# A change to a kernel

A Trainium2 kernel in Tile. Each change is traced through the code before it is run; then its result is given, and at the end why.

## The inputs

The reference program's inputs, by name, type and shape:

~~~text
x: float32 [16, 128, 256]
ctx_512: float32 [16, 128, 128]
itok_BxS2xS_0_7: int32 [16, 128, 128]
L0_attn_Wq: float32 [256, 256]
L0_attn_bq: float32 [256]
L0_attn_Wk: float32 [256, 256]
L0_attn_bk: float32 [256]
L0_attn_Wv: float32 [256, 256]
L0_attn_bv: float32 [256]
L0_attn_Wo: float32 [256, 256]
L0_attn_bo: float32 [256]
L0_xattn_proj_in: float32 [8, 512, 256]
L0_xattn_proj_out: float32 [8, 256, 512]
L0_ffn_weight: float32 [256, 256]
~~~

## The kernel

This version passes the check below.

~~~python
from contextlib import ExitStack
import concourse.bass as bass
import concourse.tile as tile
from concourse import mybir
from concourse.bass import ts
from concourse.masks import make_identity
from concourse._compat import with_exitstack
F32 = mybir.dt.float32
BF16 = mybir.dt.bfloat16
I32 = mybir.dt.int32
AF = mybir.ActivationFunctionType
ALU = mybir.AluOpType
AX = mybir.AxisListType
P = 128
MASKED = -1e30
TAKEN = -3e38
MAGIC = 12582912.0
def view(ap, offset, dims):
    return bass.AP(ap.tensor, ap.offset + offset, [ap.ap[0], *dims])
@with_exitstack
def decoder_kernel(ctx: ExitStack, tc: tile.TileContext, i: dict, out: bass.AP):
    nc = tc.nc
    NB, S, D = 16, 128, 256
    NH, DH, TOPK = 16, 16, 32
    E, DFF = 8, 512
    TB = 2
    T = TB * S
    NT = NB // TB
    DC = D // P
    FC = DFF // P
    HC = NH // DC
    NQ = S // 16
    SCALE = 1.0 / (DH ** 0.5)
    const = ctx.enter_context(tc.tile_pool(name="const", bufs=1))
    wts = ctx.enter_context(tc.tile_pool(name="wts", bufs=1))
    b1 = ctx.enter_context(tc.tile_pool(name="b1", bufs=1))
    b2 = ctx.enter_context(tc.tile_pool(name="b2", bufs=2))
    b3 = ctx.enter_context(tc.tile_pool(name="b3", bufs=3))
    PS = bass.MemoryType.PSUM
    ps = ctx.enter_context(tc.tile_pool(name="ps", bufs=4, space=PS))
    psh = ctx.enter_context(tc.tile_pool(name="psh", bufs=2, space=PS))
    pso = ctx.enter_context(tc.tile_pool(name="pso", bufs=2, space=PS))
    def psum(name, dtype=F32):
        return ps.tile([P, 512], dtype, tag="ps", name=name)
    tc.keep_in_program_order(nc.scalar.preload_act_table_set("natural_log_exp_and_others"))
    def load(t):
        xT = b2.tile([P, DC, T], F32, tag="xT", name=f"xT{t}")
        nc.sync.dma_start(xT, i["xT"][:, ts(t, T)].rearrange("(c p) s -> p c s", p=P))
        x = b2.tile([P, TB, D], F32, tag="x", name=f"x{t}")
        nc.sync.dma_start(x, i["x"][ts(t, T), :].rearrange("(b p) d -> p b d", p=P))
        return xT, x
    def load_gates(t):
        w = b2.tile([P, TB, S], F32, tag="ctx", name=f"ctx{t}")
        nc.sync.dma_start(w, i["ctx_512"][ts(t, TB)].rearrange("b k s -> k b s"))
        n = b2.tile([P, TB, S], I32, tag="tok", name=f"tok{t}")
        nc.sync.dma_start(n, i["itok"][ts(t, TB)].rearrange("b k s -> k b s"))
        return w, n
    def weight(name):
        w = wts.tile([P, DC, D], F32, tag=name, name=name)
        nc.sync.dma_start(w, i[name].rearrange("(c p) o -> p c o", p=P))
        return w
    wqT, wkT = weight("WqT"), weight("WkT")
    loaded = load(0)
    wvT = weight("WvT")
    bq = const.tile([P, DC], F32, name="bq")
    bk = const.tile([P, DC], F32, name="bk")
    nc.scalar.dma_start(bq, i["bq"])
    nc.scalar.dma_start(bk, i["bk"])
    bv = const.tile([P, D], F32, name="bv")
    bo = const.tile([P, D], F32, name="bo")
    nc.scalar.dma_start(bv, i["bv"].partition_broadcast(P))
    nc.scalar.dma_start(bo, i["bo"].partition_broadcast(P))
    woT = weight("WoT")
    gates = load_gates(0)
    hada = wts.tile([P, P], F32, name="hada")
    nc.sync.dma_start(hada, i["hada"][0:P, 0:P])
    wf = weight("Wf")
    w_in = wts.tile([P, E, DC, DFF], F32, name="w_in")
    w_out = wts.tile([P, E, FC, D], F32, name="w_out")
    for e in range(E):
        nc.sync.dma_start(w_in[:, e], i["w_in"][e].rearrange("(c p) d -> p c d", p=P))
        nc.sync.dma_start(w_out[:, e], i["w_out"][e].rearrange("(c p) d -> p c d", p=P))
    ident = const.tile([P, P], F32, name="ident")
    make_identity(nc, ident)
    ident16 = const.tile([P, P], BF16, name="ident16")
    nc.vector.tensor_copy(ident16, ident)
    cm8 = const.tile([P, HC, 16], F32, name="cm8")
    nc.gpsimd.memset(cm8, 0.0)
    nc.gpsimd.affine_select(
        out=cm8, in_=cm8, compare_op=ALU.is_ge, fill=MASKED, base=0, pattern=[[-16, HC], [-1, 16]], channel_multiplier=1
    )
    nc.gpsimd.affine_select(
        out=cm8, in_=cm8, compare_op=ALU.is_ge, fill=0.0, base=0, pattern=[[-16, HC], [0, 16]], channel_multiplier=1
    )
    cmask = const.tile([P, 16], F32, name="cmask")
    nc.vector.tensor_reduce(cmask, cm8.rearrange("p h k -> p k h"), AX.X, ALU.add)
    def zeroed(shape, n, name):
        got = []
        for k in range(n):
            z = const.tile(shape, F32, name=f"{name}{k}")
            nc.any.memset(z, 0.0)
            got.append(z)
        return got
    qblks = zeroed([P, TB, NQ, HC, 16], 2, "qblk")
    vms = zeroed([P, NH, 64], 2 * TB, "vm")
    wks = zeroed([P, 768], 3, "wk")
    exs = zeroed([P, 768], 2, "ex")
    pTs = zeroed([P, HC, S], 2, "pT")
    def room(n):
        return 64 * n if n < 4 else 256 + 128 * (n - 4)
    def keys(n):
        return slice(room(n), room(n) + 16 * (n + 1))
    def layernorm(dst, src, name):
        mv = b2.tile([P, TB, 2], F32, tag="mv", name=f"mv_{name}")
        for b in range(TB):
            st = b2.tile([P, 6], F32, tag="st", name=f"st_{name}_{b}")
            nc.vector.bn_stats(st, src[:, b])
            nc.vector.bn_aggr(mv[:, b], st)
        var = b2.tile([P, TB], F32, tag="var", name=f"var_{name}")
        nc.gpsimd.tensor_scalar(var, mv[:, :, 1], 1e-5, None, ALU.add)
        rstd = b2.tile([P, TB], F32, tag="rstd", name=f"rstd_{name}")
        nc.scalar.activation(rstd, var, AF.Ln)
        nc.scalar.activation(rstd, rstd, AF.Exp, scale=-0.5)
        nc.gpsimd.tensor_tensor(var, var, rstd, ALU.mult)
        nc.gpsimd.tensor_tensor(var, var, rstd, ALU.mult)
        nc.gpsimd.tensor_scalar(var, var, -0.5, 1.5, ALU.mult, ALU.add)
        nc.gpsimd.tensor_tensor(rstd, rstd, var, ALU.mult)
        for b in range(TB):
            nc.vector.tensor_scalar(
                dst[:, b], src[:, b], mv[:, b, 0:1], rstd[:, b : b + 1], ALU.subtract, ALU.mult
            )
    def queries_keys(t, c, xT):
        pp = psum(f"pqk{t}_{c}").rearrange("p (w s) -> p w s", w=2)
        for j, w in enumerate((wqT, wkT)):
            for cc in range(DC):
                nc.tensor.matmul(
                    pp[:, j], w[:, cc, ts(c, P)], xT[:, cc], start=cc == 0, stop=cc == DC - 1
                )
        qT = b2.tile([P, TB, S], F32, tag="qT", name=f"qT{t}_{c}")
        nc.scalar.activation(
            qT, pp[:, 0].rearrange("p (b s) -> p b s", b=TB), AF.Identity, bias=bq[:, c : c + 1]
        )
        kT = b3.tile([P, TB, S], F32, tag="kT", name=f"kT{t}_{c}")
        nc.scalar.activation(
            kT, pp[:, 1].rearrange("p (b s) -> p b s", b=TB), AF.Identity, bias=bk[:, c : c + 1]
        )
        qblk = qblks[(t * DC + c) % len(qblks)]
        for h in range(HC):
            nc.sync.dma_start(
                qblk[ts(h, DH), :, :, h].rearrange("p b m q -> p (b m) q"),
                qT[ts(h, DH)].rearrange("p b (m q) -> p (b m) q", q=16),
            )
        return qblk, kT
    def values(t, xT, x):
        for b in range(TB):
            pv = psum(f"pv{t}_{b}")
            for c in range(DC):
                nc.tensor.matmul(pv[:, :D], xT[:, c, ts(b, S)], wvT[:, c], start=c == 0, stop=c == DC - 1)
            vm = vms[(t * TB + b) % len(vms)]
            nc.vector.tensor_tensor(
                view(vm, 0, [[256, 4], [80, 4], [1, DH]]),
                pv[:, :D].rearrange("p (g h d) -> p g h d", g=4, h=4),
                bv.rearrange("p (g h d) -> p g h d", g=4, h=4),
                ALU.add,
            )
            nc.gpsimd.tensor_tensor(x[:, b], x[:, b], bo, ALU.add)
    def attn_scores(n, qblk, kT, b):
        hi, lo = psum(f"psh{n}"), psum(f"psl{n}")
        for m in range(NQ):
            dst = hi[:, ts(m - 4, 128)] if m >= 4 else lo[:, ts(m, 64)]
            nc.tensor.matmul(
                dst, qblk[:, b, m].rearrange("p h q -> p (h q)"), kT[:, b, : 128 if m >= 4 else 64], start=True, stop=True
            )
        sc = b3.tile([P, 768], F32, tag="sc", name=f"sc{n}")
        nc.scalar.copy(sc[:, 256:768], hi)
        nc.scalar.copy(sc[:, 0:256], lo[:, :256])
        for start, step in ((0, 80), (320, 144)):
            d = view(sc, start, [[step, 4], [1, 16]])
            nc.gpsimd.tensor_tensor(d, d, cmask.unsqueeze(1).to_broadcast([P, 4, 16]), ALU.add)
        return sc
    def attn_weights(n, sc):
        wk, ex = wks[n % len(wks)], exs[n % len(exs)]
        m8 = b2.tile([P, NQ, TOPK], F32, tag="m8", name=f"m8{n}")
        nb = b2.tile([P, NQ], F32, tag="nb", name=f"nb{n}")
        z = b2.tile([P, NQ], F32, tag="z", name=f"z{n}")
        for r in range(TOPK // 8):
            left = wk if r else sc
            for m in range(0 if r == 0 else 2, NQ):
                nc.vector.max(m8[:, m, ts(r, 8)], left[:, keys(m)])
            if r == 0:
                nc.vector.tensor_scalar(nb, m8[:, :, 0], -SCALE, None, ALU.mult)
                for m in range(NQ):
                    nc.scalar.activation(
                        ex[:, keys(m)], sc[:, keys(m)], AF.Exp, bias=nb[:, m : m + 1], scale=SCALE,
                        accum_out=z[:, m : m + 1] if m < 2 else None,
                    )
            for m in range(2, NQ):
                nc.vector.match_replace(wk[:, keys(m)], m8[:, m, ts(r, 8)], left[:, keys(m)], TAKEN)
        d8 = b2.tile([P, NQ - 2, TOPK], F32, tag="d8", name=f"d8{n}")
        nc.gpsimd.tensor_tensor(
            d8, m8[:, 2:], m8[:, 2:, 0:1].to_broadcast([P, NQ - 2, TOPK]), ALU.subtract
        )
        nc.scalar.activation(d8, d8, AF.Exp, scale=SCALE)
        nc.vector.tensor_reduce(z[:, 2:], d8, AX.X, ALU.add)
        rz = b2.tile([P, NQ], F32, tag="rz", name=f"rz{n}")
        nc.vector.reciprocal(rz, z)
        for m in range(2, NQ):
            nc.vector.tensor_scalar(
                wk[:, keys(m)], wk[:, keys(m)], TAKEN, rz[:, m : m + 1], ALU.is_equal, ALU.mult
            )
        nc.gpsimd.tensor_tensor(
            wk[:, 0:128].rearrange("p (m k) -> p m k", m=2),
            ex[:, 0:128].rearrange("p (m k) -> p m k", m=2),
            rz[:, 0:2].unsqueeze(2).to_broadcast([P, 2, 64]),
            ALU.mult,
        )
        nc.gpsimd.tensor_tensor(wk[:, 128:768], wk[:, 128:768], ex[:, 128:768], ALU.mult)
        return wk
    def attn_apply(n, p, vm, oT, c, b):
        hi, lo = psum(f"pth{n}"), psum(f"ptl{n}")
        for m in range(4):
            nc.tensor.transpose(lo[0:64, ts(m, P)], p[:, room(m) : room(m) + 64], ident)
        for m in range(4, NQ):
            nc.tensor.transpose(hi[:, ts(m - 4, P)], p[:, room(m) : room(m) + 128], ident)
        pT = pTs[n % len(pTs)]
        nc.scalar.copy(
            view(pT[0:64], 0, [[16, 4], [S, HC], [1, 16]]),
            lo[0:64].rearrange("p (m h q) -> p m h q", m=4, h=HC),
        )
        nc.scalar.copy(
            view(pT, 64, [[16, 4], [S, HC], [1, 16]]), hi.rearrange("p (m h q) -> p m h q", m=4, h=HC)
        )
        av = psum(f"pav{n}")
        for k in range(4):
            for g in range(2):
                h = 4 * g + k
                nc.tensor.matmul(
                    av[ts(g, 64), :S], vm[:, c * HC + h], pT[:, h], start=k == 0, stop=k == 3
                )
        nc.scalar.copy(oT[:, c, ts(b, S)], av[:, :S])
    def attn_end(t, oT, x, at):
        r = b1.tile([P, TB, D], F32, tag="r", name=f"r1_{t}")
        py = psum(f"py{t}").rearrange("p (b d) -> p b d", b=TB)
        for b in range(TB):
            for c in range(DC):
                nc.tensor.matmul(py[:, b], oT[:, c, ts(b, S)], woT[:, c], start=c == 0, stop=c == DC - 1)
        nc.vector.tensor_tensor(r, py, x, ALU.add)
        x1 = b2.tile([P, TB, D], F32, tag="x1", name=f"x1_{t}")
        layernorm(x1, r, f"a{t}")
        x1T = b2.tile([P, DC, T], F32, tag="x1T", name=f"x1T{t}")
        pt = psum(f"px1{t}")
        for b in range(TB):
            for c in range(DC):
                nc.tensor.transpose(pt[:, ts(c * TB + b, P)], x1[:, b, ts(c, P)], ident)
        nc.scalar.copy(x1T.rearrange("p c s -> p (c s)"), pt)
        at.update(x1=x1, x1T=x1T)
    def token_gates(t, w, tok):
        tf = b1.tile([P, TB, S], F32, tag="tf", name=f"tf{t}")
        nc.gpsimd.tensor_copy(tf, tok)
        pg = psum(f"pg{t}")
        for b in range(TB):
            nc.tensor.transpose(pg[:, ts(b, S)], w[:, b], ident)
            nc.tensor.transpose(pg[:, ts(TB + b, S)], tf[:, b], ident)
        wt = b1.tile([P, 2, TB, S], F32, tag="wt", name=f"wt{t}")
        nc.scalar.copy(wt.rearrange("p a b s -> p (a b s)"), pg)
        gate = b2.tile([P, TB, E], F32, tag="gate", name=f"gate{t}")
        for b in range(TB):
            for e in range(E):
                junk = b2.tile([P, S], F32, tag="junk", name=f"junk{t}_{b}_{e}")
                nc.vector.scalar_tensor_tensor(
                    junk, wt[:, 1, b], float(e), wt[:, 0, b], ALU.is_equal, ALU.mult,
                    accum_out=gate[:, b, e : e + 1],
                )
        return gate
    def experts(t, x1, x1T, gate, at):
        acc = b2.tile([P, TB, D], F32, tag="acc", name=f"acc{t}")
        def down(e, hT):
            po = pso.tile([P, TB, D], F32, tag="po", name=f"po{t}_{e}")
            for b in range(TB):
                for f in range(FC):
                    nc.tensor.matmul(
                        po[:, b], hT[:, f, ts(b, S)], w_out[:, e, f], start=f == 0, stop=f == FC - 1
                    )
                nc.vector.scalar_tensor_tensor(
                    acc[:, b], po[:, b], gate[:, b, e : e + 1], (acc if e else x1)[:, b], ALU.mult, ALU.add
                )
        waiting = None
        for e in range(E):
            hT = b2.tile([P, FC, T], F32, tag="hT", name=f"hT{t}_{e}")
            for k in range(FC // 2):
                ph = psh.tile([P, 2, T], F32, tag="ph", name=f"ph{t}_{e}_{k}")
                for f in range(2):
                    for c in range(DC):
                        nc.tensor.matmul(
                            ph[:, f], w_in[:, e, c, ts(2 * k + f, P)], x1T[:, c], start=c == 0, stop=c == DC - 1
                        )
                nc.scalar.activation(hT[:, ts(k, 2)], ph, AF.Relu)
            if waiting:
                down(*waiting)
            waiting = (e, hT)
            yield HEAVY
        down(*waiting)
        at.update(acc=acc)
    wfT = wts.tile([P, DC, D], BF16, name="wfT")
    wfs = wts.tile([P, D], F32, name="wfs")
    def ternary():
        for c in range(DC):
            s = b2.tile([P, 1], F32, tag="ws", name=f"ws{c}")
            nc.vector.tensor_reduce(s, wf[:, c], AX.X, ALU.add, apply_absolute_value=True)
            nc.vector.tensor_scalar(s, s, 1.0 / D, 1e-5, ALU.mult, ALU.max)
            rs = b2.tile([P, 1], F32, tag="wrs", name=f"wrs{c}")
            nc.vector.reciprocal(rs, s)
            up = b1.tile([P, D], F32, tag="t1", name=f"wup{c}")
            nc.vector.tensor_scalar(up, wf[:, c], rs, 0.5, ALU.mult, ALU.is_gt)
            lo = b1.tile([P, D], F32, tag="t2", name=f"wlo{c}")
            nc.vector.tensor_scalar(lo, wf[:, c], rs, -0.5, ALU.mult, ALU.is_lt)
            tern = b1.tile([P, D], BF16, tag="tern", name=f"tern{c}")
            nc.vector.tensor_tensor(tern, up, lo, ALU.subtract)
            pt = psum(f"pwf{c}", BF16)
            for k in range(DC):
                nc.tensor.transpose(pt[:, ts(k, P)], tern[:, ts(k, P)], ident16)
            nc.scalar.copy(wfT[:, :, ts(c, P)], pt[:, :D].rearrange("p (c s) -> p c s", c=DC))
            pw = psum(f"pws{c}")
            nc.tensor.matmul(pw[:, :P], s.to_broadcast([P, P]), ident, start=True, stop=True)
            nc.scalar.copy(wfs[:, ts(c, P)], pw[:, :P])
    def ffn(t, acc):
        x2 = b1.tile([P, TB, D], F32, tag="x2", name=f"x2_{t}")
        layernorm(x2, acc, f"e{t}")
        sd = b1.tile([P, TB, DC, P], F32, tag="t1", name=f"sd{t}")
        for c, op in enumerate((ALU.add, ALU.subtract)):
            nc.gpsimd.tensor_tensor(sd[:, :, c], x2[:, :, 0:P], x2[:, :, P:D], op)
        yield LIGHT
        pt = psum(f"psd{t}")
        for b in range(TB):
            for c in range(DC):
                nc.tensor.transpose(pt[:, ts(b * DC + c, P)], sd[:, b, c], ident)
        sdT = b1.tile([P, TB, DC, P], F32, tag="t2", name=f"sdT{t}")
        nc.scalar.copy(sdT.rearrange("p b c s -> p (b c s)"), pt)
        px = psum(f"pxh{t}")
        for b in range(TB):
            for c in range(DC):
                nc.tensor.matmul(px[:, ts(b * DC + c, P)], sdT[:, b, c], hada, start=True, stop=True)
        xh = b1.tile([P, TB, D], F32, tag="xh", name=f"xh{t}")
        nc.scalar.copy(xh.rearrange("p b d -> p (b d)"), px)
        yield LIGHT
        s = b2.tile([P, TB], F32, tag="qs", name=f"qs{t}")
        nc.vector.tensor_reduce(s, xh, AX.X, ALU.max, apply_absolute_value=True)
        nc.vector.tensor_scalar(s, s, 1e-5, 1.0 / 7.0, ALU.max, ALU.mult)
        rs = b2.tile([P, TB], F32, tag="qrs", name=f"qrs{t}")
        nc.vector.reciprocal(rs, s)
        q = b1.tile([P, TB, D], F32, tag="t1", name=f"q{t}")
        for b in range(TB):
            nc.vector.tensor_scalar(q[:, b], xh[:, b], rs[:, b : b + 1], MAGIC, ALU.mult, ALU.add)
        nc.vector.tensor_scalar(q, q, MAGIC, 7.0, ALU.subtract, ALU.min)
        qi = b1.tile([P, TB, D], BF16, tag="qi", name=f"qi{t}")
        nc.vector.tensor_scalar(qi, q, -8.0, None, ALU.max)
        yield LIGHT
        pq = psum(f"pq{t}", BF16)
        for b in range(TB):
            for c in range(DC):
                nc.tensor.transpose(pq[:, ts(b * DC + c, P)], qi[:, b, ts(c, P)], ident16)
        qT = b1.tile([P, TB, DC, P], BF16, tag="qiT", name=f"qiT{t}")
        nc.scalar.copy(qT.rearrange("p b c s -> p (b c s)"), pq)
        pf = psum(f"pf{t}").rearrange("p (b d) -> p b d", b=TB)
        y = b1.tile([P, TB, D], F32, tag="t2", name=f"y{t}")
        for b in range(TB):
            for c in range(DC):
                nc.tensor.matmul(pf[:, b], qT[:, b, c], wfT[:, c], start=c == 0, stop=c == DC - 1)
            nc.vector.scalar_tensor_tensor(y[:, b], pf[:, b], s[:, b : b + 1], wfs, ALU.mult, ALU.mult)
        nc.gpsimd.tensor_tensor(x2, y, x2, ALU.add)
        yield LIGHT
        layernorm(y, x2, f"f{t}")
        nc.sync.dma_start(out[ts(t, T), :].rearrange("(b p) d -> p b d", p=P), y)
        yield LIGHT
    LIGHT, HEAVY = 1, 6
    STEPS = 5 * LIGHT + E * HEAVY
    def rest(t, at, gate_inputs):
        gate = token_gates(t, *gate_inputs)
        yield from experts(t, at["x1"], at["x1T"], gate, at)
        yield from ffn(t, at["acc"])
    PER_T = DC * TB
    UNITS = NT * PER_T
    LAG = 2
    inputs, qk, outs, scores = {0: loaded}, {}, {}, {}
    gate_inputs = {0: gates}
    def project(k):
        t, c = divmod(k, DC)
        if t == NT:
            return
        qk[k] = queries_keys(t, c, inputs[t][0])
        if c == 0:
            values(t, *inputs[t])
        if c == DC - 1 and t + 1 < NT:
            inputs[t + 1] = load(t + 1)
            gate_inputs[t + 1] = load_gates(t + 1)
    def score(u):
        if u < UNITS:
            scores[u] = attn_scores(u, *qk[u // TB], u % TB)
    def apply(u, p):
        t, (c, b) = u // PER_T, divmod(u % PER_T, TB)
        attn_apply(u, p, vms[(t * TB + b) % len(vms)], outs[t], c, b)
        if u % PER_T == PER_T - 1:
            at = {}
            attn_end(t, outs[t], inputs[t][1], at)
            todo.append(rest(t, at, gate_inputs[t]))
    def steps():
        while todo:
            yield from todo.pop(0)
    todo = []
    work = steps()
    project(0)
    score(0)
    last = None
    done = 0
    for u in range(UNITS):
        t, n = divmod(u, PER_T)
        if n == 0:
            outs[t] = b2.tile([P, DC, T], F32, tag="oT", name=f"oT{t}")
        if u % TB == 0:
            project(u // TB + 1)
        score(u + 1)
        p = attn_weights(u, scores.pop(u))
        if last:
            apply(*last)
        last = (u, p)
        if u == PER_T - 1:
            ternary()
        while done * PER_T < STEPS * (u + 1 - PER_T - LAG):
            done += next(work)
    apply(*last)
    for _ in work:
        pass
def kernel(**inputs):
    import numpy as np
    import concourse.bacc as bacc
    from concourse.bass_utils import run_bass_kernel_spmd
    a = {k: np.asarray(v) for k, v in inputs.items()}
    D, P_ = 256, 128
    x = a["x"].reshape(-1, D)
    h = np.array([[1.0]])
    while h.shape[0] < D:
        h = np.block([[h, h], [h, -h]])
    laid = {
        "x": x,
        "xT": x.T,
        "ctx_512": a["ctx_512"],
        "itok": a["itok_BxS2xS_0_7"],
        "WqT": a["L0_attn_Wq"].T,
        "WkT": a["L0_attn_Wk"].T,
        "WvT": a["L0_attn_Wv"].T,
        "WoT": a["L0_attn_Wo"].T,
        "bq": a["L0_attn_bq"].reshape(2, P_).T,
        "bk": a["L0_attn_bk"].reshape(2, P_).T,
        "bv": a["L0_attn_bv"],
        "bo": a["L0_attn_bo"],
        "w_in": a["L0_xattn_proj_in"].transpose(0, 2, 1),
        "w_out": a["L0_xattn_proj_out"].transpose(0, 2, 1),
        "Wf": a["L0_ffn_weight"],
        "hada": (h / np.sqrt(D)).astype(np.float32),
    }
    nc = bacc.Bacc("TRN2", target_bir_lowering=False, num_devices=1)
    arrays, args = {}, {}
    for name, v in laid.items():
        v = np.ascontiguousarray(v)
        arrays[f"in_{name}"] = v
        args[name] = nc.dram_tensor(f"in_{name}", v.shape, mybir.dt.from_np(v.dtype), kind="ExternalInput").ap()
    out = nc.dram_tensor("out_y", x.shape, F32, kind="ExternalOutput").ap()
    with tile.TileContext(nc) as tc:
        decoder_kernel(tc, args, out)
    r = run_bass_kernel_spmd(nc, [arrays], core_ids=[0])
    return r.results[0]["out_y"].reshape(a["x"].shape)
~~~

## The check

Each version is built for the chip and then run in the instruction-level simulator with its race detector on. The run must end, and the outputs must be finite and agree with the reference within bounds. A version can fail by a data race, a semaphore race, a deadlock, NaN or inf, wrong values, a read of memory that it has not written, or a refusal by the build. The simulator fills memory that was never written with NaN and refuses most reads of bytes that still belong to an earlier tile. Tile gives a tile its slot at its first write; tiles of one tag take their slots in the order in which the code first writes them, while other ready work may be reordered; a deadlock over slots is found when the kernel is built.

## Change 1, to the kernel above

~~~diff
--- before.py
+++ after.py
@@ -23,9 +23,11 @@
     NB, S, D = 16, 128, 256
     NH, DH, TOPK = 16, 16, 32
     E, DFF = 8, 512
-    TB = 2
+    SIZES = (1, 1, 2, 2, 2, 2, 2, 2, 2)
+    FIRST = [sum(SIZES[:t]) for t in range(len(SIZES))]
+    NT = len(SIZES)
+    TB = max(SIZES)
     T = TB * S
-    NT = NB // TB
     DC = D // P
     FC = DFF // P
     HC = NH // DC
@@ -43,47 +45,59 @@
     def psum(name, dtype=F32):
         return ps.tile([P, 512], dtype, tag="ps", name=name)
     tc.keep_in_program_order(nc.scalar.preload_act_table_set("natural_log_exp_and_others"))
-    def load(t):
+    def load(t, q):
+        n, toks = SIZES[t], slice(FIRST[t] * S, (FIRST[t] + SIZES[t]) * S)
         xT = b2.tile([P, DC, T], F32, tag="xT", name=f"xT{t}")
-        nc.sync.dma_start(xT, i["xT"][:, ts(t, T)].rearrange("(c p) s -> p c s", p=P))
-        x = b2.tile([P, TB, D], F32, tag="x", name=f"x{t}")
-        nc.sync.dma_start(x, i["x"][ts(t, T), :].rearrange("(b p) d -> p b d", p=P))
+        q.dma_start(xT[:, :, : n * S], i["xT"][:, toks].rearrange("(c p) s -> p c s", p=P))
+        x = b3.tile([P, TB, D], F32, tag="x", name=f"x{t}")
+        nc.sync.dma_start(x[:, :n], i["x"][toks, :].rearrange("(b p) d -> p b d", p=P))
         return xT, x
     def load_gates(t):
-        w = b2.tile([P, TB, S], F32, tag="ctx", name=f"ctx{t}")
-        nc.sync.dma_start(w, i["ctx_512"][ts(t, TB)].rearrange("b k s -> k b s"))
-        n = b2.tile([P, TB, S], I32, tag="tok", name=f"tok{t}")
-        nc.sync.dma_start(n, i["itok"][ts(t, TB)].rearrange("b k s -> k b s"))
-        return w, n
-    def weight(name):
+        n, bs = SIZES[t], slice(FIRST[t], FIRST[t] + SIZES[t])
+        w = b3.tile([P, TB, S], F32, tag="ctx", name=f"ctx{t}")
+        nc.sync.dma_start(w[:, :n], i["ctx_512"][bs].rearrange("b k s -> k b s"))
+        k = b3.tile([P, TB, S], I32, tag="tok", name=f"tok{t}")
+        nc.sync.dma_start(k[:, :n], i["itok"][bs].rearrange("b k s -> k b s"))
+        return w, k
+    def weight(name, loads):
         w = wts.tile([P, DC, D], F32, tag=name, name=name)
-        nc.sync.dma_start(w, i[name].rearrange("(c p) o -> p c o", p=P))
+        src = i[name].rearrange("(c p) o -> p c o", p=P)
+        for q, cols in loads:
+            q.dma_start(w[:, :, cols], src[:, :, cols])
         return w
-    wqT, wkT = weight("WqT"), weight("WkT")
-    loaded = load(0)
-    wvT = weight("WvT")
     bq = const.tile([P, DC], F32, name="bq")
     bk = const.tile([P, DC], F32, name="bk")
+    wqT = weight("WqT", [(nc.sync, ts(0, P))])
+    wkT = weight("WkT", [(nc.scalar, ts(0, P))])
     nc.scalar.dma_start(bq, i["bq"])
     nc.scalar.dma_start(bk, i["bk"])
+    loaded = load(0, nc.sync)
+    for w, name in ((wqT, "WqT"), (wkT, "WkT")):
+        nc.sync.dma_start(w[:, :, ts(1, P)], i[name].rearrange("(c p) o -> p c o", p=P)[:, :, ts(1, P)])
+    wvT = weight("WvT", [(nc.sync, slice(0, D))])
     bv = const.tile([P, D], F32, name="bv")
     bo = const.tile([P, D], F32, name="bo")
     nc.scalar.dma_start(bv, i["bv"].partition_broadcast(P))
     nc.scalar.dma_start(bo, i["bo"].partition_broadcast(P))
-    woT = weight("WoT")
-    gates = load_gates(0)
+    next_loaded = load(1, nc.sync)
+    woT = weight("WoT", [(nc.sync, slice(0, D))])
+    gates0 = load_gates(0)
     hada = wts.tile([P, P], F32, name="hada")
-    nc.sync.dma_start(hada, i["hada"][0:P, 0:P])
-    wf = weight("Wf")
+    wf = wts.tile([P, DC, D], F32, tag="Wf", name="Wf")
     w_in = wts.tile([P, E, DC, DFF], F32, name="w_in")
     w_out = wts.tile([P, E, FC, D], F32, name="w_out")
-    for e in range(E):
-        nc.sync.dma_start(w_in[:, e], i["w_in"][e].rearrange("(c p) d -> p c d", p=P))
-        nc.sync.dma_start(w_out[:, e], i["w_out"][e].rearrange("(c p) d -> p c d", p=P))
-    ident = const.tile([P, P], F32, name="ident")
-    make_identity(nc, ident)
-    ident16 = const.tile([P, P], BF16, name="ident16")
-    nc.vector.tensor_copy(ident16, ident)
+    def load_experts(es):
+        for e in es:
+            nc.sync.dma_start(w_in[:, e], i["w_in"][e].rearrange("(c p) d -> p c d", p=P))
+            nc.sync.dma_start(w_out[:, e], i["w_out"][e].rearrange("(c p) d -> p c d", p=P))
+    load_experts(range(0, 3))
+    hmask = const.tile([P, HC], F32, name="hmask")
+    nc.gpsimd.memset(hmask, 1.0)
+    for base, step in ((0, 1), (DH - 1, -1)):
+        nc.gpsimd.affine_select(
+            out=hmask, in_=hmask, compare_op=ALU.is_ge, fill=0.0, base=base, pattern=[[-DH * step, HC]],
+            channel_multiplier=step,
+        )
     cm8 = const.tile([P, HC, 16], F32, name="cm8")
     nc.gpsimd.memset(cm8, 0.0)
     nc.gpsimd.affine_select(
@@ -94,71 +108,89 @@
     )
     cmask = const.tile([P, 16], F32, name="cmask")
     nc.vector.tensor_reduce(cmask, cm8.rearrange("p h k -> p k h"), AX.X, ALU.add)
-    def zeroed(shape, n, name):
-        got = []
-        for k in range(n):
-            z = const.tile(shape, F32, name=f"{name}{k}")
-            nc.any.memset(z, 0.0)
-            got.append(z)
-        return got
-    qblks = zeroed([P, TB, NQ, HC, 16], 2, "qblk")
-    vms = zeroed([P, NH, 64], 2 * TB, "vm")
-    wks = zeroed([P, 768], 3, "wk")
-    exs = zeroed([P, 768], 2, "ex")
-    pTs = zeroed([P, HC, S], 2, "pT")
+    ident = const.tile([P, P], F32, name="ident")
+    make_identity(nc, ident)
+    ident16 = const.tile([P, P], BF16, name="ident16")
+    nc.gpsimd.tensor_copy(ident16, ident)
+    def buffers(shape, n, name):
+        return [const.tile(shape, F32, name=f"{name}{k}") for k in range(n)]
+    wks = buffers([P, 768], 3, "wk")
+    exs = buffers([P, 768], 2, "ex")
+    pTs = buffers([P, HC, S], 2, "pT")
+    vms = buffers([P, NH, 64], 4, "vm")
+    qblks = buffers([P, TB, NQ, HC, 16], 2, "qblk")
+    for eng, z in (
+        (nc.vector, wks[0]), (nc.scalar, exs[0]), (nc.gpsimd, vms[0]), (nc.gpsimd, wks[1]), (nc.gpsimd, exs[1]),
+        (nc.gpsimd, pTs[0]), (nc.gpsimd, vms[1]), (nc.gpsimd, pTs[1]), (nc.gpsimd, wks[2]),
+        (nc.gpsimd, qblks[0][:, 1]), (nc.gpsimd, qblks[1][:, 1]), (nc.gpsimd, vms[2]), (nc.gpsimd, vms[3]),
+    ):
+        if eng is nc.scalar:
+            eng.activation(z, wqT[:, 0, 0:1].to_broadcast(z.shape), AF.Copy, scale=0.0)
+        else:
+            eng.memset(z, 0.0)
     def room(n):
         return 64 * n if n < 4 else 256 + 128 * (n - 4)
     def keys(n):
         return slice(room(n), room(n) + 16 * (n + 1))
     def layernorm(dst, src, name):
+        n = src.shape[1]
         mv = b2.tile([P, TB, 2], F32, tag="mv", name=f"mv_{name}")
-        for b in range(TB):
+        for b in range(n):
             st = b2.tile([P, 6], F32, tag="st", name=f"st_{name}_{b}")
             nc.vector.bn_stats(st, src[:, b])
             nc.vector.bn_aggr(mv[:, b], st)
-        var = b2.tile([P, TB], F32, tag="var", name=f"var_{name}")
-        nc.gpsimd.tensor_scalar(var, mv[:, :, 1], 1e-5, None, ALU.add)
-        rstd = b2.tile([P, TB], F32, tag="rstd", name=f"rstd_{name}")
+        var = b2.tile([P, TB], F32, tag="var", name=f"var_{name}")[:, :n]
+        nc.gpsimd.tensor_scalar(var, mv[:, :n, 1], 1e-5, None, ALU.add)
+        rstd = b2.tile([P, TB], F32, tag="rstd", name=f"rstd_{name}")[:, :n]
         nc.scalar.activation(rstd, var, AF.Ln)
         nc.scalar.activation(rstd, rstd, AF.Exp, scale=-0.5)
         nc.gpsimd.tensor_tensor(var, var, rstd, ALU.mult)
         nc.gpsimd.tensor_tensor(var, var, rstd, ALU.mult)
         nc.gpsimd.tensor_scalar(var, var, -0.5, 1.5, ALU.mult, ALU.add)
         nc.gpsimd.tensor_tensor(rstd, rstd, var, ALU.mult)
-        for b in range(TB):
+        for b in range(n):
             nc.vector.tensor_scalar(
                 dst[:, b], src[:, b], mv[:, b, 0:1], rstd[:, b : b + 1], ALU.subtract, ALU.mult
             )
     def queries_keys(t, c, xT):
+        n = SIZES[t]
         pp = psum(f"pqk{t}_{c}").rearrange("p (w s) -> p w s", w=2)
         for j, w in enumerate((wqT, wkT)):
             for cc in range(DC):
                 nc.tensor.matmul(
-                    pp[:, j], w[:, cc, ts(c, P)], xT[:, cc], start=cc == 0, stop=cc == DC - 1
+                    pp[:, j, : n * S], w[:, cc, ts(c, P)], xT[:, cc, : n * S], start=cc == 0, stop=cc == DC - 1
                 )
-        qT = b2.tile([P, TB, S], F32, tag="qT", name=f"qT{t}_{c}")
+        kT = b3.tile([P, TB, S], F32, tag="kT", name=f"kT{t}_{c}")
+        qblk = qblks[(t * DC + c) % len(qblks)]
+        ins = None
+        if t == 0:
+            for h in range(HC):
+                nc.vector.tensor_scalar(
+                    qblk[:, 0, :, h], pp[:, 0, :S].rearrange("p (m q) -> p m q", q=16), bq[:, c : c + 1],
+                    hmask[:, h : h + 1], ALU.add, ALU.mult,
+                )
+        else:
+            qT = b2.tile([P, TB, S], F32, tag="qT", name=f"qT{t}_{c}")
+            nc.scalar.activation(
+                qT[:, :n], pp[:, 0, : n * S].rearrange("p (b s) -> p b s", b=n), AF.Identity, bias=bq[:, c : c + 1]
+            )
         nc.scalar.activation(
-            qT, pp[:, 0].rearrange("p (b s) -> p b s", b=TB), AF.Identity, bias=bq[:, c : c + 1]
+            kT[:, :n], pp[:, 1, : n * S].rearrange("p (b s) -> p b s", b=n), AF.Identity, bias=bk[:, c : c + 1]
         )
-        kT = b3.tile([P, TB, S], F32, tag="kT", name=f"kT{t}_{c}")
-        nc.scalar.activation(
-            kT, pp[:, 1].rearrange("p (b s) -> p b s", b=TB), AF.Identity, bias=bk[:, c : c + 1]
-        )
-        qblk = qblks[(t * DC + c) % len(qblks)]
-        for h in range(HC):
-            nc.sync.dma_start(
-                qblk[ts(h, DH), :, :, h].rearrange("p b m q -> p (b m) q"),
-                qT[ts(h, DH)].rearrange("p b (m q) -> p (b m) q", q=16),
-            )
-        return qblk, kT
+        if t:
+            for h in range(HC):
+                ins = nc.sync.dma_start(
+                    qblk[ts(h, DH), :n, :, h].rearrange("p b m q -> p (b m) q"),
+                    qT[ts(h, DH), :n].rearrange("p b (m q) -> p (b m) q", q=16),
+                )
+        return qblk, kT, ins
     def values(t, xT, x):
-        for b in range(TB):
+        for b in range(SIZES[t]):
             pv = psum(f"pv{t}_{b}")
             for c in range(DC):
                 nc.tensor.matmul(pv[:, :D], xT[:, c, ts(b, S)], wvT[:, c], start=c == 0, stop=c == DC - 1)
-            vm = vms[(t * TB + b) % len(vms)]
             nc.vector.tensor_tensor(
-                view(vm, 0, [[256, 4], [80, 4], [1, DH]]),
+                view(vms[(FIRST[t] + b) % len(vms)], 0, [[256, 4], [80, 4], [1, DH]]),
                 pv[:, :D].rearrange("p (g h d) -> p g h d", g=4, h=4),
                 bv.rearrange("p (g h d) -> p g h d", g=4, h=4),
                 ALU.add,
@@ -171,7 +203,7 @@
             nc.tensor.matmul(
                 dst, qblk[:, b, m].rearrange("p h q -> p (h q)"), kT[:, b, : 128 if m >= 4 else 64], start=True, stop=True
             )
-        sc = b3.tile([P, 768], F32, tag="sc", name=f"sc{n}")
+        sc = b2.tile([P, 768], F32, tag="sc", name=f"sc{n}")
         nc.scalar.copy(sc[:, 256:768], hi)
         nc.scalar.copy(sc[:, 0:256], lo[:, :256])
         for start, step in ((0, 80), (320, 144)):
@@ -196,6 +228,7 @@
                     )
             for m in range(2, NQ):
                 nc.vector.match_replace(wk[:, keys(m)], m8[:, m, ts(r, 8)], left[:, keys(m)], TAKEN)
+            yield
         d8 = b2.tile([P, NQ - 2, TOPK], F32, tag="d8", name=f"d8{n}")
         nc.gpsimd.tensor_tensor(
             d8, m8[:, 2:], m8[:, 2:, 0:1].to_broadcast([P, NQ - 2, TOPK]), ALU.subtract
@@ -215,8 +248,9 @@
             ALU.mult,
         )
         nc.gpsimd.tensor_tensor(wk[:, 128:768], wk[:, 128:768], ex[:, 128:768], ALU.mult)
-        return wk
-    def attn_apply(n, p, vm, oT, c, b):
+        yield
+    def attn_apply(n, vm, oT, c, b):
+        p = wks[n % len(wks)]
         hi, lo = psum(f"pth{n}"), psum(f"ptl{n}")
         for m in range(4):
             nc.tensor.transpose(lo[0:64, ts(m, P)], p[:, room(m) : room(m) + 64], ident)
@@ -238,52 +272,62 @@
                     av[ts(g, 64), :S], vm[:, c * HC + h], pT[:, h], start=k == 0, stop=k == 3
                 )
         nc.scalar.copy(oT[:, c, ts(b, S)], av[:, :S])
-    def attn_end(t, oT, x, at):
+    def attn_end(t, oT, x):
+        n = SIZES[t]
         r = b1.tile([P, TB, D], F32, tag="r", name=f"r1_{t}")
         py = psum(f"py{t}").rearrange("p (b d) -> p b d", b=TB)
-        for b in range(TB):
+        for b in range(n):
             for c in range(DC):
                 nc.tensor.matmul(py[:, b], oT[:, c, ts(b, S)], woT[:, c], start=c == 0, stop=c == DC - 1)
-        nc.vector.tensor_tensor(r, py, x, ALU.add)
+        nc.vector.tensor_tensor(r[:, :n], py[:, :n], x[:, :n], ALU.add)
         x1 = b2.tile([P, TB, D], F32, tag="x1", name=f"x1_{t}")
-        layernorm(x1, r, f"a{t}")
+        layernorm(x1[:, :n], r[:, :n], f"a{t}")
+        return x1
+    def transposed(t, x1):
+        n = SIZES[t]
         x1T = b2.tile([P, DC, T], F32, tag="x1T", name=f"x1T{t}")
-        pt = psum(f"px1{t}")
-        for b in range(TB):
-            for c in range(DC):
-                nc.tensor.transpose(pt[:, ts(c * TB + b, P)], x1[:, b, ts(c, P)], ident)
-        nc.scalar.copy(x1T.rearrange("p c s -> p (c s)"), pt)
-        at.update(x1=x1, x1T=x1T)
-    def token_gates(t, w, tok):
+        pt = psum(f"px1{t}").rearrange("p (c s) -> p c s", c=DC)
+        for b in range(n):
+            for c in range(DC):
+                nc.tensor.transpose(pt[:, c, ts(b, S)], x1[:, b, ts(c, P)], ident)
+        nc.scalar.copy(x1T[:, :, : n * S], pt[:, :, : n * S])
+        return x1T
+    gates = {}
+    def token_gates(t):
+        n, (w, tok) = SIZES[t], gate_inputs.pop(t)
         tf = b1.tile([P, TB, S], F32, tag="tf", name=f"tf{t}")
-        nc.gpsimd.tensor_copy(tf, tok)
-        pg = psum(f"pg{t}")
-        for b in range(TB):
-            nc.tensor.transpose(pg[:, ts(b, S)], w[:, b], ident)
-            nc.tensor.transpose(pg[:, ts(TB + b, S)], tf[:, b], ident)
+        nc.gpsimd.tensor_copy(tf[:, :n], tok[:, :n])
+        pg = psum(f"pg{t}").rearrange("p (a b s) -> p a b s", a=2, b=TB)
+        for b in range(n):
+            nc.tensor.transpose(pg[:, 0, b], w[:, b], ident)
+            nc.tensor.transpose(pg[:, 1, b], tf[:, b], ident)
         wt = b1.tile([P, 2, TB, S], F32, tag="wt", name=f"wt{t}")
-        nc.scalar.copy(wt.rearrange("p a b s -> p (a b s)"), pg)
-        gate = b2.tile([P, TB, E], F32, tag="gate", name=f"gate{t}")
-        for b in range(TB):
-            for e in range(E):
+        nc.scalar.copy(wt[:, :, :n], pg[:, :, :n])
+        gates[t] = gate = b2.tile([P, TB, E], F32, tag="gate", name=f"gate{t}")
+        yield
+        for e in range(E):
+            for b in range(n):
                 junk = b2.tile([P, S], F32, tag="junk", name=f"junk{t}_{b}_{e}")
                 nc.vector.scalar_tensor_tensor(
                     junk, wt[:, 1, b], float(e), wt[:, 0, b], ALU.is_equal, ALU.mult,
                     accum_out=gate[:, b, e : e + 1],
                 )
-        return gate
-    def experts(t, x1, x1T, gate, at):
-        acc = b2.tile([P, TB, D], F32, tag="acc", name=f"acc{t}")
+            if e % 2:
+                yield
+    def experts(t, x1, x1T, acc):
+        n = SIZES[t]
+        up_cost, down_cost = 0.2 + 0.8 * n, 1.8
         def down(e, hT):
             po = pso.tile([P, TB, D], F32, tag="po", name=f"po{t}_{e}")
-            for b in range(TB):
+            for b in range(n):
                 for f in range(FC):
                     nc.tensor.matmul(
                         po[:, b], hT[:, f, ts(b, S)], w_out[:, e, f], start=f == 0, stop=f == FC - 1
                     )
                 nc.vector.scalar_tensor_tensor(
-                    acc[:, b], po[:, b], gate[:, b, e : e + 1], (acc if e else x1)[:, b], ALU.mult, ALU.add
+                    acc[:, b], po[:, b], gates[t][:, b, e : e + 1], (acc if e else x1)[:, b], ALU.mult, ALU.add
                 )
+                yield down_cost
         waiting = None
         for e in range(E):
             hT = b2.tile([P, FC, T], F32, tag="hT", name=f"hT{t}_{e}")
@@ -292,18 +336,23 @@
                 for f in range(2):
                     for c in range(DC):
                         nc.tensor.matmul(
-                            ph[:, f], w_in[:, e, c, ts(2 * k + f, P)], x1T[:, c], start=c == 0, stop=c == DC - 1
+                            ph[:, f, : n * S], w_in[:, e, c, ts(2 * k + f, P)], x1T[:, c, : n * S],
+                            start=c == 0, stop=c == DC - 1,
                         )
-                nc.scalar.activation(hT[:, ts(k, 2)], ph, AF.Relu)
+                nc.scalar.activation(hT[:, ts(k, 2), : n * S], ph[:, :, : n * S], AF.Relu)
+                yield up_cost
             if waiting:
-                down(*waiting)
+                yield from down(*waiting)
             waiting = (e, hT)
-            yield HEAVY
-        down(*waiting)
-        at.update(acc=acc)
+            yield None
+        yield from down(*waiting)
+    def cost(n):
+        return E * (2 * (0.2 + 0.8 * n) + 1.8 * n)
     wfT = wts.tile([P, DC, D], BF16, name="wfT")
     wfs = wts.tile([P, D], F32, name="wfs")
     def ternary():
+        nc.sync.dma_start(hada, i["hada"][0:P, 0:P])
+        nc.sync.dma_start(wf, i["Wf"].rearrange("(c p) o -> p c o", p=P))
         for c in range(DC):
             s = b2.tile([P, 1], F32, tag="ws", name=f"ws{c}")
             nc.vector.tensor_reduce(s, wf[:, c], AX.X, ALU.add, apply_absolute_value=True)
@@ -323,111 +372,164 @@
             pw = psum(f"pws{c}")
             nc.tensor.matmul(pw[:, :P], s.to_broadcast([P, P]), ident, start=True, stop=True)
             nc.scalar.copy(wfs[:, ts(c, P)], pw[:, :P])
-    def ffn(t, acc):
-        x2 = b1.tile([P, TB, D], F32, tag="x2", name=f"x2_{t}")
-        layernorm(x2, acc, f"e{t}")
-        sd = b1.tile([P, TB, DC, P], F32, tag="t1", name=f"sd{t}")
+    def ffn(t, b0, n, acc, last, tiles):
+        tag = f"{t}_{b0}"
+        eng = nc.vector if last else nc.gpsimd
+        def tmp(name, tg, dtype=F32):
+            if name not in tiles:
+                tiles[name] = b1.tile([P, TB, D], dtype, tag=tg, name=f"{name}{t}")
+            return tiles[name][:, b0 : b0 + n]
+        x2 = tmp("x2", "x2")
+        layernorm(x2, acc[:, b0 : b0 + n], f"e{tag}")
+        sd = tmp("sd", "t1")
         for c, op in enumerate((ALU.add, ALU.subtract)):
-            nc.gpsimd.tensor_tensor(sd[:, :, c], x2[:, :, 0:P], x2[:, :, P:D], op)
-        yield LIGHT
-        pt = psum(f"psd{t}")
-        for b in range(TB):
-            for c in range(DC):
-                nc.tensor.transpose(pt[:, ts(b * DC + c, P)], sd[:, b, c], ident)
-        sdT = b1.tile([P, TB, DC, P], F32, tag="t2", name=f"sdT{t}")
-        nc.scalar.copy(sdT.rearrange("p b c s -> p (b c s)"), pt)
-        px = psum(f"pxh{t}")
-        for b in range(TB):
-            for c in range(DC):
-                nc.tensor.matmul(px[:, ts(b * DC + c, P)], sdT[:, b, c], hada, start=True, stop=True)
-        xh = b1.tile([P, TB, D], F32, tag="xh", name=f"xh{t}")
-        nc.scalar.copy(xh.rearrange("p b d -> p (b d)"), px)
-        yield LIGHT
-        s = b2.tile([P, TB], F32, tag="qs", name=f"qs{t}")
+            eng.tensor_tensor(sd[:, :, ts(c, P)], x2[:, :, 0:P], x2[:, :, P:D], op)
+        yield
+        pt = psum(f"psd{tag}").rearrange("p (b d) -> p b d", b=TB)
+        for b in range(n):
+            for c in range(DC):
+                nc.tensor.transpose(pt[:, b, ts(c, P)], sd[:, b, ts(c, P)], ident)
+        sdT = tmp("sdT", "t2")
+        nc.scalar.copy(sdT, pt[:, :n])
+        yield
+        px = psum(f"pxh{tag}").rearrange("p (b d) -> p b d", b=TB)
+        for b in range(n):
+            for c in range(DC):
+                nc.tensor.matmul(px[:, b, ts(c, P)], sdT[:, b, ts(c, P)], hada, start=True, stop=True)
+        xh = tmp("xh", "xh")
+        nc.scalar.copy(xh, px[:, :n])
+        yield
+        s = b2.tile([P, TB], F32, tag="qs", name=f"qs{tag}")[:, :n]
         nc.vector.tensor_reduce(s, xh, AX.X, ALU.max, apply_absolute_value=True)
         nc.vector.tensor_scalar(s, s, 1e-5, 1.0 / 7.0, ALU.max, ALU.mult)
-        rs = b2.tile([P, TB], F32, tag="qrs", name=f"qrs{t}")
+        rs = b2.tile([P, TB], F32, tag="qrs", name=f"qrs{tag}")[:, :n]
         nc.vector.reciprocal(rs, s)
-        q = b1.tile([P, TB, D], F32, tag="t1", name=f"q{t}")
-        for b in range(TB):
+        q = tmp("q", "t1")
+        for b in range(n):
             nc.vector.tensor_scalar(q[:, b], xh[:, b], rs[:, b : b + 1], MAGIC, ALU.mult, ALU.add)
         nc.vector.tensor_scalar(q, q, MAGIC, 7.0, ALU.subtract, ALU.min)
-        qi = b1.tile([P, TB, D], BF16, tag="qi", name=f"qi{t}")
+        qi = tmp("qi", "qi", BF16)
         nc.vector.tensor_scalar(qi, q, -8.0, None, ALU.max)
-        yield LIGHT
-        pq = psum(f"pq{t}", BF16)
-        for b in range(TB):
-            for c in range(DC):
-                nc.tensor.transpose(pq[:, ts(b * DC + c, P)], qi[:, b, ts(c, P)], ident16)
-        qT = b1.tile([P, TB, DC, P], BF16, tag="qiT", name=f"qiT{t}")
-        nc.scalar.copy(qT.rearrange("p b c s -> p (b c s)"), pq)
-        pf = psum(f"pf{t}").rearrange("p (b d) -> p b d", b=TB)
-        y = b1.tile([P, TB, D], F32, tag="t2", name=f"y{t}")
-        for b in range(TB):
-            for c in range(DC):
-                nc.tensor.matmul(pf[:, b], qT[:, b, c], wfT[:, c], start=c == 0, stop=c == DC - 1)
+        yield
+        pq = psum(f"pq{tag}", BF16).rearrange("p (b d) -> p b d", b=TB)
+        for b in range(n):
+            for c in range(DC):
+                nc.tensor.transpose(pq[:, b, ts(c, P)], qi[:, b, ts(c, P)], ident16)
+        qT = tmp("qiT", "qiT", BF16)
+        nc.scalar.copy(qT, pq[:, :n])
+        yield
+        pf = psum(f"pf{tag}").rearrange("p (b d) -> p b d", b=TB)
+        y = tmp("y", "t2")
+        for b in range(n):
+            for c in range(DC):
+                nc.tensor.matmul(pf[:, b], qT[:, b, ts(c, P)], wfT[:, c], start=c == 0, stop=c == DC - 1)
             nc.vector.scalar_tensor_tensor(y[:, b], pf[:, b], s[:, b : b + 1], wfs, ALU.mult, ALU.mult)
-        nc.gpsimd.tensor_tensor(x2, y, x2, ALU.add)
-        yield LIGHT
-        layernorm(y, x2, f"f{t}")
-        nc.sync.dma_start(out[ts(t, T), :].rearrange("(b p) d -> p b d", p=P), y)
-        yield LIGHT
-    LIGHT, HEAVY = 1, 6
-    STEPS = 5 * LIGHT + E * HEAVY
-    def rest(t, at, gate_inputs):
-        gate = token_gates(t, *gate_inputs)
-        yield from experts(t, at["x1"], at["x1T"], gate, at)
-        yield from ffn(t, at["acc"])
-    PER_T = DC * TB
-    UNITS = NT * PER_T
-    LAG = 2
-    inputs, qk, outs, scores = {0: loaded}, {}, {}, {}
-    gate_inputs = {0: gates}
-    def project(k):
-        t, c = divmod(k, DC)
-        if t == NT:
+        eng.tensor_tensor(x2, y, x2, ALU.add)
+        layernorm(y, x2, f"f{tag}")
+        toks = slice((FIRST[t] + b0) * S, (FIRST[t] + b0 + n) * S)
+        nc.sync.dma_start(out[toks, :].rearrange("(b p) d -> p b d", p=P), y)
+        yield
+    units = [(t, c, b) for t in range(NT) for c in range(DC) for b in range(SIZES[t])]
+    inputs, qk, outs, scores = {0: loaded, 1: next_loaded}, {}, {}, {}
+    gate_inputs = {0: gates0}
+    small, todo = [], []
+    projected = []
+    def project(u):
+        if u >= len(units) or units[u][:2] in projected:
             return
-        qk[k] = queries_keys(t, c, inputs[t][0])
+        t, c, _ = units[u]
+        projected.append((t, c))
+        *qk[t, c], ins = queries_keys(t, c, inputs[t][0])
         if c == 0:
             values(t, *inputs[t])
-        if c == DC - 1 and t + 1 < NT:
-            inputs[t + 1] = load(t + 1)
+        if (t, c) == (1, 1):
+            with tc.issue_after(ins.ins):
+                load_experts(range(3, E))
+        if c == DC - 1 and 0 < t < NT - 1:
+            inputs[t + 1] = load(t + 1, nc.sync)
+        if c == DC - 1 and t < NT - 1:
             gate_inputs[t + 1] = load_gates(t + 1)
     def score(u):
-        if u < UNITS:
-            scores[u] = attn_scores(u, *qk[u // TB], u % TB)
-    def apply(u, p):
-        t, (c, b) = u // PER_T, divmod(u % PER_T, TB)
-        attn_apply(u, p, vms[(t * TB + b) % len(vms)], outs[t], c, b)
-        if u % PER_T == PER_T - 1:
-            at = {}
-            attn_end(t, outs[t], inputs[t][1], at)
-            todo.append(rest(t, at, gate_inputs[t]))
-    def steps():
-        while todo:
-            yield from todo.pop(0)
-    todo = []
-    work = steps()
-    project(0)
-    score(0)
-    last = None
-    done = 0
-    for u in range(UNITS):
-        t, n = divmod(u, PER_T)
-        if n == 0:
-            outs[t] = b2.tile([P, DC, T], F32, tag="oT", name=f"oT{t}")
-        if u % TB == 0:
-            project(u // TB + 1)
-        score(u + 1)
-        p = attn_weights(u, scores.pop(u))
-        if last:
-            apply(*last)
-        last = (u, p)
-        if u == PER_T - 1:
+        if u < len(units):
+            t, c, b = units[u]
+            scores[u] = attn_scores(u, *qk[t, c], b)
+    def attention():
+        project(0)
+        project(1)
+        score(0)
+        before = []
+        for u, (t, c, b) in enumerate(units):
+            if (c, b) == (0, 0):
+                outs[t] = b2.tile([P, DC, T], F32, tag="oT", name=f"oT{t}")
+            project(u + 2)
+            score(u + 1)
+            for _ in attn_weights(u, scores.pop(u)):
+                yield t
+                if before:
+                    before.pop(0)()
+            last = c == DC - 1 and b == SIZES[t] - 1
+            before = after(u, t, c, b, last)
+            if last:
+                small.append((t, token_gates(t)))
+        for step in before:
+            step()
+    def after(u, t, c, b, last):
+        at = {}
+        def products():
+            attn_apply(u, vms[(FIRST[t] + b) % len(vms)], outs[t], c, b)
+        def end():
+            at["x1"] = attn_end(t, outs[t], inputs[t][1])
+        def turn():
+            todo.append((t, at["x1"], transposed(t, at["x1"])))
+        return [products, end, turn] if last else [products]
+    def rest():
+        ready = None
+        for t in range(NT):
+            while not todo:
+                yield None
+            _, x1, x1T = todo.pop(0)
+            while small and small[0][0] <= t:
+                for _ in small.pop(0)[1]:
+                    pass
+            acc = b2.tile([P, TB, D], F32, tag="acc", name=f"acc{t}")
+            for c in experts(t, x1, x1T, acc):
+                if c is None:
+                    if ready:
+                        next(ready, None)
+                else:
+                    yield c
+            if t < NT - 1:
+                ready = ffn(t, 0, SIZES[t], acc, False, {})
+        tiles = {}
+        ends = [ffn(t, b, 1, acc, True, tiles) for b in range(SIZES[t])]
+        while ends:
+            for f in list(ends):
+                if next(f, 0) == 0:
+                    ends.remove(f)
+        yield 0.0
+    def pace(k):
+        k -= steps_of[0]
+        got = 0.0
+        for t in range(1, NT):
+            part = min(max(k, 0), steps_of[t])
+            got += cost(SIZES[t - 1]) * part / steps_of[t]
+            k -= steps_of[t]
+        return got
+    work = rest()
+    done = 0.0
+    steps_of = [5 * DC * n for n in SIZES]
+    count = 0
+    for t in attention():
+        count += 1
+        if small and next(small[0][1], 0) == 0:
+            small.pop(0)
+        while done < pace(count - 4):
+            c = next(work)
+            if c is None:
+                break
+            done += c
+        if count == 15:
             ternary()
-        while done * PER_T < STEPS * (u + 1 - PER_T - LAG):
-            done += next(work)
-    apply(*last)
     for _ in work:
         pass
 def kernel(**inputs):
~~~

### Trace

**1. Hunks in order.**
- Sizes: `SIZES` gives nine groups of (1,1,2×7). `FIRST` = 0,1,2,4,6,8,10,12,14. `TB` = 2 and `T` = 256 are kept.
- Loads: partial DMA fills. `x`, `ctx`, `tok` move to three slots. `WqT` and `WkT` are split by columns, and `load_experts` covers 0..2 then 3..7. `hada` and `wf` are loaded in `ternary`.
- New `hmask`; `ident` moved down.
- Buffers are zeroed by a listed sequence; `qblks[k][:, 0]` is left out.
- `layernorm` takes n from the shape. `queries_keys` builds `qblk` on Vector for t = 0.
- `sc` goes from three slots to two.
- `attn_weights`, `token_gates`, `down`, `ffn` become generators; `attn_end` is split.
- `ffn` takes b0, n and a shared `tiles` dict. The driver is new: `project`, `attention`, `after`, `rest`, `pace`.

**2. SBUF space.** Bytes per partition, rounded to 32:
- const: bq, bk, hmask 96; bv, bo 2048; ident 512; ident16 256; cm8 512; cmask 64; qblk 2×8192; vm 4×4096; wk 9216; ex 6144; pT 8192. Sum 59808.
- wts: 5×2048 + 512 + 32768×2 + 1024×2 = 78336.
- b1: r, wt, t1, t2, x2, xh 12288; tf, qi, qiT 3072; tern 512. Sum 15872.
- b2: xT, x1, x1T, acc, oT 10240; qT 1024; sc 3072; m8 1024; d8 768; junk 512; hT 4096; gate 64; eleven small tiles 352. Sum 21152, doubled 42304.
- b3: (1024 + 2048 + 1024 + 1024)×3 = 15360.

The total is 211680. The Trainium skill's SBUF page puts the usable size near 208 KiB, so about 1,200 remain. The old total was 210624. Any builder constants are unseen; the growth is 1056 bytes. It fits, narrowly.

PSUM is unchanged at 4 + 2 + 2 = 8 banks.

**3. Is every byte of `qblk` written before the scores read it?** The list zeroes `qblks[0][:, 1]` and `qblks[1][:, 1]` only. For t = 0, c = 0 and 1 select index 0 and 1. The loop writes `qblk[:, 0, :, h]` for all 8 h on all 128 partitions, 8×16 elements each, which fills half 0 completely.

`hmask` keeps p − 16h ≥ 0 and 15 + 16h − p ≥ 0, exactly the head's 16 partitions. Elsewhere (pp + bq)·0 = 0, with `pp` finite. Later groups overwrite only the diagonal blocks by DMA. Both pointer scalars are F32 and the only tensor input is PSUM, legal on Vector. Initialised throughout.

**4. Is `qblk` overwritten too early?** (t·2 + c) % 2 = c.
- Start: project(0), project(1), score(0).
- u = 0: project(2) is (1,0), which rewrites `qblks[0]` after score(0); then score(1) reads index 1.
- u = 1: project(3) is (1,1), after score(1).
- u = 2: project(4) is (2,0), after score(2), emitted at u = 1.
- u = 4: (2,1) follows score(3), emitted at u = 2.
- u = 6: (3,0) follows scores 4 and 5.

The program order is right throughout, and Tile orders the accesses. `kT` with three slots: (1,1) at u = 1 takes (0,0)'s slot after score(0); (2,0) at u = 2 takes (0,1)'s after score(1).

**5. `vms`.** Values for t = 3 write indices 0 and 1 at u = 6. The last user, unit 3, has its products emitted in unit 4. Values for t = 4 write 2 and 3 at u = 10; unit 7 is consumed during u = 8. Same index formula at write and read.

**6. Zeroed buffers.** The list holds wks 0,1,2, exs 0,1, pTs 0,1 and vms 0..3, all of them. `exs[0]` comes from `AF.Copy` with `scale=0.0` over a `wqT[:, 0, 0:1]` column that the first WqT load writes. Zero times a finite weight is ±0, and ACTIVATE computes func(scale·in + bias). The gaps of `ex` enter `wk[:, 0:128]` as 0·rz = 0. Correct values.

**7. Slot counts.**
- `sc`: score(u+1) needs sc(u−1), whose reads were emitted in the previous unit. Two slots are enough.
- `xT`: load(2) at u = 1 reuses xT0, read last by project(1) and values(0).
- `x`: load(3) at u = 4 reuses x0, read by attn_end(0) during unit 2.
- `ctx`/`tok`: load_gates(3) at u = 4 reuses group 0's slot. `token_gates(0)` is queued after unit 1 and first advanced in unit 2, where it reads both. load_gates(4) at u = 8 needs group 1's, read in unit 4.

No first write precedes its predecessor's readers.

**8. Partial groups, n = 1.** Are unwritten halves read? `pp[:, 1, : n * S]`, `py[:, :n]`, `pt[:, :, : n * S]`, `wt[:, :, :n]`, `ph[:, :, : n * S]`, `mv[:, :n, 1]`, `x[:, :n]` all stop at the written part. `hT` is read at `ts(b, S)` with b < n. Each PSUM group is started and stopped before the next opens in its bank, so the clearing of written bits harms none.

**9. Driver.** `attn_weights` yields 4 + 1 = 5 times, matching `steps_of`. After group 0 (10 steps), products, end and turn run after yields 1, 2 and 3 of unit 2. Experts start at count 15, where k = 11 and `pace` is positive; `todo` is filled by then. If not, `yield None` breaks the loop.

Experts 3..7 are loaded in project((1,1)) at u = 1, before that. `ins` is the last DMA there, not None, since t = 1; `.ins` on it is builder detail not printed. `pace` tops out at the cost of groups 0..7, so `next(work)` never runs out inside the loop.

Last group: `for step in before` fills `todo`, and `small` is drained in `rest` before the gates are read.

**10. `ternary` against `ffn`.** It runs at count 15. ffn(0) first advances at experts(1)'s first None, while attention on group 2 runs (count above 20). `hada`, `wfT`, `wfs` are written first. Tags t1 and t2 do not cross.

**11. `ffn` progress.** Six stages, eight Nones per group, so ffn(t−1) ends inside experts(t). In the last group two generators share `tiles` in lockstep. `q` replaces `sd` (one slot of t1) in stage 4, and both reads of `sd` are in stage 2. `y` replaces `sdT` in stage 6, both reads in stage 3. `qs` has one tile each of two slots. No circular slot wait forms.

**12. PSUM held across yields.** `pg`, `pt`, `px`, `pq`, `pf`, `ph` are all evacuated before their yield. `po` in `down` spans a yield, but it has two slots of its own tag, and nothing emitted between needs that tag. Closed.

**13. Weighing.** No fault follows from the printed lines. The riskiest new access is the score matmul's read of `qblk[:, 0]`, no longer memset; the all-partition masked write `qblk[:, 0, :, h]` closes it. The remaining doubts are the margin of about 1,200 bytes and the builder's acceptance of the new forms. The forecast is a pass.

Verdict before the run: it passes the check (chance of passing: 87 in 100).

### Result

The version passed the check.

## Why change 1 passed

A near version deadlocked:

~~~text
DeadlockException: Deadlock detected!
Tile x2_8_1_7200 (needed by I-7214, InstTensorScalarPtr from kernel.py::152) is waiting for a slot of tag 'x2' of pool 'b1' (bufs=1); all of that tag's slots are held by x2_8_0_7182.
If the tiles on a line above must be live at the same time, raise bufs= for their tag or give some of them another tag.
  line 567, in kernel: with tile.TileContext(nc) as tc:
~~~

From that version to this one (the hunks that bear on the fault; 5 others are left out):

~~~diff
--- before.py
+++ after.py
@@ -373,12 +373,14 @@
             nc.tensor.matmul(pw[:, :P], s.to_broadcast([P, P]), ident, start=True, stop=True)
             nc.scalar.copy(wfs[:, ts(c, P)], pw[:, :P])
-    def ffn(t, b0, n, acc, last):
+    def ffn(t, b0, n, acc, last, tiles):
         tag = f"{t}_{b0}"
         eng = nc.vector if last else nc.gpsimd
-        def tmp(name, dtype=F32):
-            return b1.tile([P, TB, D], dtype, tag=name, name=f"{name}_{tag}")[:, b0 : b0 + n]
-        x2 = tmp("x2")
+        def tmp(name, tg, dtype=F32):
+            if name not in tiles:
+                tiles[name] = b1.tile([P, TB, D], dtype, tag=tg, name=f"{name}{t}")
+            return tiles[name][:, b0 : b0 + n]
+        x2 = tmp("x2", "x2")
         layernorm(x2, acc[:, b0 : b0 + n], f"e{tag}")
-        sd = tmp("t1")
+        sd = tmp("sd", "t1")
         for c, op in enumerate((ALU.add, ALU.subtract)):
             eng.tensor_tensor(sd[:, :, ts(c, P)], x2[:, :, 0:P], x2[:, :, P:D], op)
@@ -403,9 +405,9 @@
         rs = b2.tile([P, TB], F32, tag="qrs", name=f"qrs{tag}")[:, :n]
         nc.vector.reciprocal(rs, s)
-        q = tmp("t1")
+        q = tmp("q", "t1")
         for b in range(n):
             nc.vector.tensor_scalar(q[:, b], xh[:, b], rs[:, b : b + 1], MAGIC, ALU.mult, ALU.add)
         nc.vector.tensor_scalar(q, q, MAGIC, 7.0, ALU.subtract, ALU.min)
-        qi = tmp("qi", BF16)
+        qi = tmp("qi", "qi", BF16)
         nc.vector.tensor_scalar(qi, q, -8.0, None, ALU.max)
         yield
@@ -498,6 +500,7 @@
                     yield c
             if t < NT - 1:
-                ready = ffn(t, 0, SIZES[t], acc, False)
-        ends = [ffn(t, b, 1, acc, True) for b in range(SIZES[t])]
+                ready = ffn(t, 0, SIZES[t], acc, False, {})
+        tiles = {}
+        ends = [ffn(t, b, 1, acc, True, tiles) for b in range(SIZES[t])]
         while ends:
             for f in list(ends):
~~~

The easiest place to break is the last group. `ends` holds two `ffn` generators, and `for f in list(ends)` advances both one stage at a time, while pool `b1` has one slot per tag. Each half first writes `x2` in its first stage and still reads it in the sixth, in `eng.tensor_tensor(x2, y, x2, ALU.add)` and the second `layernorm`.

In the near version `tmp` made a tile per call. `x2_8_1` needed the only slot of tag `x2` while `x2_8_0` held it. `x2_8_0` could be released only after sixth-stage work, which needs the first half's `q`; that `q` takes its slot of tag `t1` after the second half's `sd`, which the code writes first, and that `sd` needs `x2_8_1`: this is the cycle. The message names exactly this pair.

Here `if name not in tiles` with the shared `tiles = {}` makes one `x2` for group 8, and the halves write disjoint `b0 : b0 + n` slices. Two different names under one tag are also safe: `q` takes over `t1` from `sd` in stage 4, after both halves have read `sd` in stage 2. Earlier groups pass a fresh `{}` and run one generator at a time.

The deciding rule comes from the message and the task's slot rule: a tile gets its slot at its first write, and a second live tile of a full tag waits. The near version deadlocked in the build, so it produced no program for a chip.

The trace in hindsight. The forecast was right. Step 11 decided it: two generators "share `tiles` in lockstep", and `q` follows both reads of `sd`. That closes the place where the near version broke, although step 13 ranked the read of `qblk[:, 0]` as the riskiest access.

Two statements in the trace are false, and neither changes the verdict. Step 8 says that each PSUM group is started and stopped before the next opens in its bank. In `attn_apply` the loop over `k` outside `g` keeps two groups of `av` open at once in one bank. They are safe because `av[ts(g, 64), :S]` puts them in different quadrants, and the Trainium skill's PSUM page says that groups in different quadrants of one bank are independent. Step 1 lists `ffn` among the functions that become generators, but it already was one, with its `yield LIGHT` lines. Recounted: 211680 bytes in SBUF with about 1,200 left, 210624 before; five yields per unit; experts starting at count 15; six `ffn` stages against eight `None` yields.

The pass settles two open doubts for the build: the narrow space margin, and `.ins` on the last DMA, which step 9 rested on builder detail not printed. Nothing here was run on a chip.

To carry over. When generators that draw from a pool with one slot per tag are interleaved, check whether one generator's first write of a tag falls before the other's last use of it. If so, let both write slices of one shared tile, or, as the message says, raise `bufs=` or use another tag. With a shared tile, check also that a later tile of that tag comes after every generator's reads of the earlier one.
